# A change to a kernel

A Trainium2 kernel in raw Bass. Each change is traced through the code before it is run; then its result is given, and at the end why.

## The inputs

From the reference program:

~~~python
kernel_name = 'mk_dlrm_tower_d1_rec_r8_34af9f'
~~~

The reference program's inputs, by name, type and shape:

~~~text
dense_ctx: float32 [512, 16]
ids: int32 [512, 24]
tbl_0: float32 [125000, 16]
tbl_1: float32 [1000, 16]
tbl_2: float32 [125000, 16]
tbl_3: float32 [1000, 16]
tbl_4: float32 [125000, 16]
tbl_5: float32 [1000, 16]
tbl_6: float32 [12500, 16]
tbl_7: float32 [1000, 16]
tbl_8: float32 [1250, 16]
tbl_9: float32 [125000, 16]
tbl_10: float32 [1000, 16]
tbl_11: float32 [1000, 16]
tbl_12: float32 [12500, 16]
tbl_13: float32 [1250, 16]
tbl_14: float32 [1000, 16]
tbl_15: float32 [1000, 16]
tbl_16: float32 [1250, 16]
tbl_17: float32 [1000, 16]
tbl_18: float32 [125000, 16]
tbl_19: float32 [12500, 16]
tbl_20: float32 [125000, 16]
tbl_21: float32 [1000, 16]
tbl_22: float32 [1250, 16]
tbl_23: float32 [125000, 16]
W_top1: float32 [208, 512]
b_top1: float32 [512]
W_top2: float32 [512, 256]
b_top2: float32 [256]
W_top3: float32 [256, 1]
L0_rec_W0: float32 [576, 64]
L0_rec_W1: float32 [1536, 64]
L0_rec_W2: float32 [1536, 64]
~~~

## The kernel

This version passes the check below. Lines that stand in the diff are not repeated here, as marked.

~~~python
import concourse.bass as bass
from concourse import mybir
from contextlib import ExitStack
import numpy as np
F32 = mybir.dt.float32
BF16 = mybir.dt.bfloat16
I32 = mybir.dt.int32
ALU = mybir.AluOpType
ACT = mybir.ActivationFunctionType
# ... lines 10 to 25 stand in the diff
W0K = 6
# ... lines 27 to 47 stand in the diff
        w0p = sb("w0p", [PR, PT, H])
# ... lines 49 to 399 stand in the diff
    for m, (i, j) in enumerate(pairs):
        add[i, m] = add[j, m] = 1
        if i != j:
            fold[i * F + j, m] = fold[j * F + i, m] = 0.5
        else:
# ... lines 405 to 431 stand in the diff
    dlrm_tower(nc, args, out)
    r = run(nc, [arrays], core_ids=[0])
    return r.results[0]["out"]
~~~

## The check

Each version is built for the chip and then run in the instruction-level simulator with its race detector on. The run must end, and the outputs must be finite and agree with the reference within bounds. A version can fail by a data race, a semaphore race, a deadlock, NaN or inf, wrong values, a read of memory that it has not written, or a refusal by the build. The simulator fills memory that was never written with NaN and refuses most reads of bytes that still belong to an earlier tile.

## Change 1, to the kernel above

~~~diff
--- before.py
+++ after.py
@@ -10,16 +10,16 @@
 AX = mybir.AxisListType
 B, F, D, H = 512, 24, 16, 64
 PARTS = 3
-XP = PARTS * F
-TILE_B = 128
-TILES = B // TILE_B
 UNIT_B = 64
 UNITS = B // UNIT_B
 GB = 8
 GROUPS = UNIT_B // GB
 CG = GROUPS // 2
 CHUNK = CG * GB * D
+POS = 2 * CHUNK
 FH = F // 2
+TS = 4
+DS = (FH - TS) // 2
 PAIRS = F * (F + 1) // 2
 PT = 3
 PR = PAIRS // PT
@@ -27,21 +27,27 @@
 W0R = F * F // W0K
 GF = (FH + 1) * GB
 D_CTX, N1, N2 = 16, 512, 256
-C_PAIR, C_SPREAD, C_JOIN, C_EYE = 0, PAIRS, PAIRS + FH * 128, PAIRS + FH * 128 + F
-C_BF = C_EYE + 128
+M1, M2 = N1 // 128, N2 // 128
+C_PAIR, C_SPREAD = 0, PAIRS
+C_JOIN = C_SPREAD + TS * 128
+C_EYE = C_JOIN + F
+C_SEL = C_EYE + 64
 C_F32 = 128 + GB
+BATCHES = ((0, 6), (6, 2))
 def dlrm_tower(nc, a, out):
     ctx = ExitStack()
     with ctx:
         def sb(name, shape, dt=F32):
             return ctx.enter_context(nc.sbuf_tensor(name, shape, dt))
-        def ps(name):
-            return ctx.enter_context(nc.psum_tensor(name, [128, 512], F32))
+        def ps(name, cols=512):
+            return ctx.enter_context(nc.psum_tensor(name, [128, cols], F32))
         def sem(name):
             return ctx.enter_context(nc.semaphore(name))
-        ids = sb("ids_sb", [128, TILES, F], I32)
-        emb = sb("emb", [128, TILES, F * D])
-        cbf = sb("cbf", [128, C_BF], BF16)
+        ids = sb("ids_sb", [128, UNITS, FH], I32)
+        first_row = sb("first_row_sb", [128, FH], I32)
+        rows = sb("rows", [128, UNITS, FH], I32)
+        sel_f32 = sb("sel_f32", [128, C_SEL])
+        sel = sb("sel", [128, C_SEL], BF16)
         cf = sb("cf", [128, C_F32])
         fold = sb("fold", [W0R, W0K, PAIRS])
         w0 = sb("w0", [W0R, W0K, H])
@@ -49,351 +55,438 @@
         w1 = sb("w1", [128, FH, H])
         w2 = sb("w2", [128, FH, H])
         wt1a = sb("wt1a", [128, N1])
-        wt1b = sb("wt1b", [H + D_CTX, N1])
-        wt2 = sb("wt2", [128, N1 // 128, N2])
-        wt3 = sb("wt3", [128, N2 // 128])
-        b1 = sb("b1", [128, N1 // 128])
-        b2 = sb("b2", [128, N2 // 128])
-        rest1 = sb("rest1", [128, F * D])
-        xs = sb("xs", [128, D, XP], BF16)
-        xt = sb("xt", [XP, 2, GROUPS * 128], BF16)
+        wt1b = sb("wt1b", [128, N1])
+        wt1c = sb("wt1c", [D_CTX, N1])
+        wt2 = sb("wt2", [128, M1, N2])
+        wt3 = sb("wt3", [128, M2])
+        b1 = sb("b1", [128, M1])
+        b2 = sb("b2", [128, M2])
+        dense = sb("dense", [D_CTX, B])
+        emb = sb("emb", [128, 2, FH * D])
+        rest = sb("rest", [128, FH * D])
+        xs = sb("xs", [128, D, 64], BF16)
+        xt = sb("xt", [128, 2, POS], BF16)
+        xf = sb("xf", [F, POS])
+        xf_dram = nc.dram_tensor("xf_dram", (2, F, POS), F32, kind="Internal").ap()
+        xspread = sb("xspread", [128, FH - TS, POS])
         xdiag = sb("xdiag", [128, 2, GROUPS, F + 1, GB])
         sq = sb("sq", [PR, PT, 2, CHUNK])
-        x1 = sb("x1", [128, 2, 2, CHUNK])
-        prod = sb("prod", [128, 3, 2, CHUNK])
+        x1 = sb("x1", [128, 2, POS])
+        prod = sb("prod", [128, 3, POS])
         x2 = sb("x2", [128, CHUNK])
         x2t = sb("x2t", [128, CG, 128])
         gram = sb("gram", [128, UNITS * FH * UNIT_B])
         z12 = sb("z12", [128, B])
-        z3d = sb("z3d", [H + D_CTX, B])
-        h1 = sb("h1", [128, N1 // 128, B])
-        h2 = sb("h2", [128, N2 // 128, B])
+        z3 = sb("z3", [128, B])
+        h1 = sb("h1", [128, M1, B])
+        h2 = sb("h2", [128, M2, B])
         y = sb("y", [1, B])
-        spread_ps = [ps(f"spread{i}") for i in range(4)]
+        spread_ps = [ps(f"spread{i}", POS) for i in range(2)]
         x2_ps, x1_ps, pair_ps, misc = ps("x2_ps"), ps("x1_ps"), ps("pair_ps"), ps("misc")
         misc_bf = misc[:, :].bitcast(BF16)
-        ids_in, cbf_in, cf_in, w0_in, w1_in, w2_in = (sem(n) for n in (
-            "ids_in", "cbf_in", "cf_in", "w0_in", "w1_in", "w2_in"))
-        top_in, ctx_in, ones_in = sem("top_in"), sem("ctx_in"), sem("ones_in")
-        gathered = [sem(f"gathered{k}") for k in range(TILES)]
+        ids_in, rows_done, sel_in, sel_done, cf_in = (sem(n) for n in (
+            "ids_in", "rows_done", "sel_in", "sel_done", "cf_in"))
+        w0_in, w1_in, w2_in, top_in, pad_done, ones_done = (sem(n) for n in (
+            "w0_in", "w1_in", "w2_in", "top_in", "pad_done", "ones_done"))
+        gathered = [sem("gathered_even"), sem("gathered_odd")]
         split_step, split_done = sem("split_step"), sem("split_done")
         w0p_mm, w0p_done = sem("w0p_mm"), sem("w0p_done")
         xt_mm, xt_done = sem("xt_mm"), sem("xt_done")
+        xf_mm, xf_done, xf_stored = sem("xf_mm"), sem("xf_done"), sem("xf_stored")
+        spread_in = [sem("spread_in0"), sem("spread_in1")]
         join_mm, xdiag_done = sem("join_mm"), sem("xdiag_done")
         pair_mm, sq_done = sem("pair_mm"), sem("sq_done")
         x1_mm, x1_done, z1_done = sem("x1_mm"), sem("x1_done"), sem("z1_done")
         spread_mm, prod_done, x2_mm, x2_done = sem("spread_mm"), sem("prod_done"), sem("x2_mm"), sem("x2_done")
         x2t_mm, x2t_done = sem("x2t_mm"), sem("x2t_done")
         gram_mm, gram_done = sem("gram_mm"), sem("gram_done")
-        z3_mm, z3_done = sem("z3_mm"), sem("z3_done")
-        h1_mm, h1_act, h1_dve = sem("h1_mm"), sem("h1_act"), sem("h1_dve")
-        h2_mm, h2_act, h2_dve = sem("h2_mm"), sem("h2_act"), sem("h2_dve")
-        y_mm, y_done, stored = sem("y_mm"), sem("y_done"), sem("stored")
+        z3_mm, z3_done, h1_mm, h1_done = sem("z3_mm"), sem("z3_done"), sem("h1_mm"), sem("h1_done")
+        h2_mm, h2_done, y_mm, y_done, stored = (sem(n) for n in ("h2_mm", "h2_done", "y_mm", "y_done", "stored"))
         eye_f = cf[:, 0:128]
         block_mask = cf[:, 128:128 + GB]
+        first_pairs = [spread_ps[0][:, 0:512], spread_ps[0][:, 512:], spread_ps[1][:, 0:512],
+                       spread_ps[1][:, 512:], pair_ps[:, :], x2_ps[:, :]]
         block = ctx.enter_context(nc.Block())
+        def all_units(engine, unit):
+            unit(0, 0, True, False)
+            with engine.Fori(0, (UNITS - 2) // 2) as i:
+                for s in range(2):
+                    unit(2 * i + 1 + s, 1 - s, False, False)
+            unit(UNITS - 1, 1, False, True)
         @block.sync
         def _(sp):
-            sp.dma_start(ids[:, :, :], a["ids"].rearrange("(t p) f -> p t f", p=TILE_B)).then_inc(ids_in, 16)
+            by_half = a["ids"].rearrange("(u b) (q f) -> q b u f", b=UNIT_B, q=2)
+            for q in range(2):
+                sp.dma_start(ids[64 * q:64 * q + 64, :, :], by_half[q]).then_inc(ids_in, 16)
+            sp.dma_start(first_row[:, :], a["first_row"][:, :]).then_inc(ids_in, 16)
             sp.dma_start(fold[:, :, :], a["const_fold"].rearrange("(k p) n -> p k n", p=W0R)).then_inc(w0_in, 16)
             sp.dma_start(w0[:, :, :], a["L0_rec_W0"].rearrange("(k p) o -> p k o", p=W0R)).then_inc(w0_in, 16)
             sp.dma_start(cf[:, :], a["const_f32"][:, :]).then_inc(cf_in, 16)
             for w, name, got in ((w1, "L0_rec_W1", w1_in), (w2, "L0_rec_W2", w2_in)):
-                rows = a[name].rearrange("(q t h) o -> q h t o", q=2, t=FH)
+                by_step = a[name].rearrange("(q t h) o -> q h t o", q=2, t=FH)
                 for q in range(2):
-                    sp.dma_start(w[H * q:H * q + H, :, :], rows[q]).then_inc(got, 16)
-            sp.wait_ge(y_done, 1)
+                    sp.dma_start(w[H * q:H * q + H, :, :], by_step[q]).then_inc(got, 16)
+            def spread(v, half, is_first):
+                sp.wait_ge(xf_done, 2 * v + 2)
+                sp.dma_start(xf_dram[half], xf[:, :]).then_inc(xf_stored, 16)
+                sp.wait_ge(xf_stored, 16 * v + 16)
+                for s in range(2):
+                    if not is_first:
+                        sp.wait_ge(prod_done, FH * v - DS * (1 - s))
+                    for q in range(2):
+                        t0 = FH * q + TS + DS * s
+                        sp.dma_start(xspread[H * q:H * q + H, DS * s:DS * (s + 1), :],
+                                     xf_dram[half, t0:t0 + DS, :].unsqueeze(0).broadcast_to([H, DS, POS]),
+                                     ).then_inc(spread_in[s], 16)
+            def unit(u, half, is_first, is_last):
+                if not is_last:
+                    spread(u + 1, 1 - half, False)
+            spread(0, 0, True)
+            all_units(sp, unit)
+            sp.wait_ge(y_done, len(BATCHES))
             sp.dma_start(out.rearrange("b o -> o b"), y[:, :]).then_inc(stored, 16)
             sp.wait_ge(stored, 16)
         @block.gpsimd
         def _(pool):
-            for p in range(2):
-                if p == 0:
-                    pool.wait_ge(cf_in, 16)
-                for g in range(GROUPS):
-                    nc.gpsimd.tensor_copy(xdiag[:, p, g, F, :], block_mask).then_inc(ones_in, 1)
-            pool.wait_ge(ids_in, 16)
-            for k in range(TILES):
-                for f in range(F):
+            nc.gpsimd.memset(xs[:, :, PARTS * FH:], 0.0).then_inc(pad_done, 1)
+            pool.wait_ge(ids_in, 48)
+            nc.gpsimd.tensor_tensor(rows[:, :, :], ids[:, :, :],
+                                    first_row[:, :].unsqueeze(1).broadcast_to([128, UNITS, FH]),
+                                    ALU.add).then_inc(rows_done, 1)
+            pool.wait_ge(rows_done, 1)
+            for u in range(UNITS):
+                if u >= 2:
+                    pool.wait_ge(split_done, u - 1)
+                for f in range(FH):
                     nc.gpsimd.indirect_dma_start(
-                        out=emb[:, k, f * D:(f + 1) * D], out_offset=None, in_=a[f"tbl_{f}"][:, :],
-                        in_offset=bass.IndirectOffsetOnAxis(ap=ids[:, k, f:f + 1], axis=0),
-                    ).then_inc(gathered[k], 16)
+                        out=emb[:, u % 2, D * f:D * (f + 1)], out_offset=None, in_=a["tables"][:, :],
+                        in_offset=bass.IndirectOffsetOnAxis(ap=rows[:, u, f:f + 1], axis=0),
+                    ).then_inc(gathered[u % 2], 16)
         @block.tensor
         def _(pe):
-            def pair_sum(i, xt_half):
-                k, c = i // 2, i % 2
-                nc.tensor.matmul(pair_ps[0:PR, :], cbf[0:XP, C_PAIR + PR * k:C_PAIR + PR * (k + 1)],
-                                 xt[:, xt_half, CHUNK * c:CHUNK * (c + 1)], start=True, stop=True).then_inc(pair_mm, 1)
-            def spread(v, t, half):
+            def spread(t, half):
                 for c in range(2):
-                    nc.tensor.matmul(spread_ps[2 * (t % 2) + c][:, :],
-                                     cbf[0:XP, C_SPREAD + 128 * t:C_SPREAD + 128 * (t + 1)],
-                                     xt[:, half, CHUNK * c:CHUNK * (c + 1)], start=True, stop=True).then_inc(spread_mm, 1)
-            def back(w, half, t, with_front, last_unit=False):
+                    last = nc.tensor.matmul(spread_ps[t % 2][:, CHUNK * c:CHUNK * (c + 1)],
+                                            sel[:, C_SPREAD + 128 * t:C_SPREAD + 128 * (t + 1)],
+                                            xt[:, half, CHUNK * c:CHUNK * (c + 1)], start=True, stop=True)
+                last.then_inc(spread_mm, 1)
+            def back(w, half, t, front_next, own_bank=None):
                 if t == 0:
                     pe.wait_ge(x2_done, w + 1)
-                    pe.wait_ge(xdiag_done, w + 1)
-                    if not last_unit:
-                        pe.wait_ge(xdiag_done, w + 2)
+                    pe.wait_ge(xdiag_done, w + 2 if own_bank is None else UNITS)
                     for g in range(CG):
                         last = nc.tensor.transpose(misc[:, 128 * g:128 * (g + 1)], x2[:, 128 * g:128 * (g + 1)], eye_f)
                     last.then_inc(x2t_mm, 1)
-                if t in (2, 4):
-                    c = (t - 2) // 2
+                if t in (4, 6):
+                    c = (t - 4) // 2
                     pe.wait_ge(x2t_done, w + 1)
-                    if c == 0 and with_front:
-                        pe.wait_ge(xt_done, w + 3)
-                    if c == 1:
+                    if c == 0 and front_next:
+                        pe.wait_ge(xf_done, 2 * w + 6)
+                    if c == 1 and own_bank is None:
                         pe.wait_ge(gram_done, 2 * w + 1)
+                    sums = own_bank if c == 1 and own_bank is not None else misc
                     for g in range(CG):
                         for q in range(2):
-                            n = (FH + q) * GB
                             last = nc.tensor.matmul(
-                                misc[H * q:H * q + H, GF * g:GF * g + n], x2t[:, g, H * c:H * c + H],
+                                sums[H * q:H * q + H, GF * g:GF * g + (FH + q) * GB], x2t[:, g, H * c:H * c + H],
                                 xdiag[:, half, CG * c + g, FH * q:FH * q + FH + q, :].rearrange("p f b -> p (f b)"),
                                 start=True, stop=True)
                     last.then_inc(gram_mm, 1)
-            def front(v, half, rows, t, behind):
-                if t == 1:
-                    if behind:
-                        pe.wait_ge(x2t_done, v - 1)
-                    elif v > 0:
-                        pe.wait_ge(xdiag_done, v)
+            def front_waits(v, is_first, behind):
+                pe.wait_ge(split_done, v + 1)
+                if behind:
+                    pe.wait_ge(x2t_done, v - 1)
+                elif not is_first:
+                    pe.wait_ge(xdiag_done, v)
+            def front(v, half, t, is_first, behind):
+                if t == 2:
                     for d in range(D):
-                        last = nc.tensor.transpose(misc_bf[0:XP, UNIT_B * d:UNIT_B * (d + 1)], xs[rows:rows + UNIT_B, d, :],
-                                                   cbf[rows:rows + UNIT_B, C_EYE + rows:C_EYE + rows + UNIT_B])
+                        for q in range(2):
+                            last = nc.tensor.transpose(misc_bf[64 * q:64 * q + 64, UNIT_B * d:UNIT_B * (d + 1)],
+                                                       xs[64 * q:64 * q + 64, d, :],
+                                                       sel[64 * q:64 * q + 64, C_EYE:C_EYE + 64])
                     last.then_inc(xt_mm, 1)
-                if t == 2:
+                if t == 3:
                     pe.wait_ge(xt_done, v + 1)
-                if 2 <= t <= 7:
-                    i = t - 2
-                    if i or behind or not isinstance(v, int) or v > 0:
+                    for c in range(2):
+                        last = nc.tensor.matmul(misc[64 * c:64 * c + F, :], sel[:, C_JOIN:C_JOIN + F],
+                                                xt[:, half, CHUNK * c:CHUNK * (c + 1)], start=True, stop=True)
+                    last.then_inc(xf_mm, 1)
+                if 3 <= t <= 8:
+                    i = t - 3
+                    if not is_first:
                         pe.wait_ge(sq_done, 6 * v + i)
-                    pair_sum(i, half)
-                if t == 5:
+                    k, c = i // 2, i % 2
+                    nc.tensor.matmul((first_pairs[i] if is_first else pair_ps)[0:PR, :],
+                                     sel[:, C_PAIR + PR * k:C_PAIR + PR * (k + 1)],
+                                     xt[:, half, CHUNK * c:CHUNK * (c + 1)], start=True, stop=True).then_inc(pair_mm, 1)
+                if t == 7:
+                    pe.wait_ge(xf_done, 2 * v + 2)
                     if behind:
                         pe.wait_ge(gram_done, 2 * v - 2)
                     for g in range(GROUPS):
                         last = nc.tensor.matmul(misc[:, F * g:F * (g + 1)], xt[:, half, 128 * g:128 * (g + 1)],
-                                                cbf[0:XP, C_JOIN:C_JOIN + F], start=True, stop=True)
+                                                sel[:, C_JOIN:C_JOIN + F], start=True, stop=True)
                     last.then_inc(join_mm, 1)
-                if t in (5, 7, 9):
-                    k = (t - 5) // 2
+                if t in (6, 8, 9):
+                    k = (6, 8, 9).index(t)
                     pe.wait_ge(sq_done, 6 * v + 2 * k + 2)
-                    if k == 0 and not (isinstance(v, int) and v == 0):
+                    if k == 0 and not is_first:
                         pe.wait_ge(x1_done, 4 * v)
                     for c in range(2):
                         last = nc.tensor.matmul(x1_ps[H * c:H * c + H, :], w0p[:, k, :], sq[:, k, c, :],
                                                 start=(k == 0), stop=(k == PT - 1))
                     if k == PT - 1:
                         last.then_inc(x1_mm, 1)
+            g_all = gram[:, :].rearrange("p (u f b) -> p f u b", f=FH, b=UNIT_B)
+            def mlp(n, step):
+                u0, un = BATCHES[n]
+                cols = slice(UNIT_B * u0, UNIT_B * (u0 + un))
+                width = UNIT_B * un
+                hidden = [spread_ps[m // 2][:, CHUNK * (m % 2):CHUNK * (m % 2) + width] for m in range(M1)]
+                if step == 0:
+                    pe.wait_ge(gram_done, 2 * (u0 + un))
+                    pe.wait_ge(x1_done, 4 * UNITS)
+                    for t in range(0, FH, 2):
+                        for s in range(2):
+                            last = nc.tensor.matmul(x1_ps[H * s:H * s + H, 0:width], w2[:, t + s, :],
+                                                    g_all[:, t + s, u0:u0 + un, :], start=(t == 0), stop=(t == FH - 2))
+                    last.then_inc(z3_mm, 1)
+                if step == 1:
+                    pe.wait_ge(z1_done, u0 + un)
+                    for m in range(M1):
+                        nc.tensor.matmul(hidden[m], wt1c[:, 128 * m:128 * (m + 1)], dense[:, cols], start=True, stop=False)
+                        nc.tensor.matmul(hidden[m], wt1a[:, 128 * m:128 * (m + 1)], z12[:, cols], start=False, stop=False)
+                if step == 2:
+                    pe.wait_ge(z3_done, n + 1)
+                    for m in range(M1):
+                        nc.tensor.matmul(hidden[m], wt1b[:, 128 * m:128 * (m + 1)], z3[:, cols], start=False,
+                                         stop=True).then_inc(h1_mm, 1)
+                if step == 3:
+                    for k in range(M1):
+                        pe.wait_ge(h1_done, M1 * n + k + 1)
+                        for m in range(M2):
+                            last = nc.tensor.matmul((pair_ps, x1_ps)[m][:, 0:width], wt2[:, k, 128 * m:128 * (m + 1)],
+                                                    h1[:, k, cols], start=(k == 0), stop=(k == M1 - 1))
+                            if k == M1 - 1:
+                                last.then_inc(h2_mm, 1)
+                if step == 4:
+                    if n == 0:
+                        pe.wait_ge(gram_done, 2 * (UNITS - 1))
+                    for k in range(M2):
+                        pe.wait_ge(h2_done, M2 * n + k + 1)
+                        last = nc.tensor.matmul(misc[0:1, 0:width], wt3[:, k:k + 1], h2[:, k, cols],
+                                                start=(k == 0), stop=(k == M2 - 1))
+                    last.then_inc(y_mm, 1)
             def unit(u, half, is_first, is_last):
                 for t in range(FH):
                     n = FH * u + t
-                    pe.wait_ge(prod_done, 2 * n + 2)
-                    if t == FH - 2 and not is_last:
+                    if t == 2 and not is_last:
+                        front_waits(u + 1, False, not is_first)
+                    pe.wait_ge(prod_done, n + 1)
+                    if t + 2 < TS:
+                        spread(t + 2, half)
+                    if t >= FH - 2 and not is_last:
                         pe.wait_ge(xt_done, u + 2)
-                    if t < FH - 2:
-                        spread(u, t + 2, half)
-                    elif not is_last:
-                        spread(u + 1, t + 2 - FH, 1 - half)
+                        spread(t + 2 - FH, 1 - half)
                     if t == 0 and not is_first:
                         pe.wait_ge(x2_done, u)
                     for c in range(2):
-                        last = nc.tensor.matmul(x2_ps[H * c:H * c + H, :], w1[:, t, :], prod[:, t % 3, c, :],
+                        last = nc.tensor.matmul(x2_ps[H * c:H * c + H, :], w1[:, t, :],
+                                                prod[:, t % 3, CHUNK * c:CHUNK * (c + 1)],
                                                 start=(t == 0), stop=(t == FH - 1))
                     last.then_inc(x2_mm, 1)
                     if not is_first:
                         back(u - 1, 1 - half, t, not is_last)
                     if not is_last:
-                        if t == 1 and half == 1:
-                            pe.wait_ge(split_done, (u + 3) // 2)
-                        front(u + 1, 1 - half, UNIT_B * (1 - half), t, not is_first)
+                        front(u + 1, 1 - half, t, False, not is_first)
+                    elif t in MLP_STEPS:
+                        mlp(0, MLP_STEPS.index(t))
             pe.wait_ge(w0_in, 32)
             for k in range(PT):
                 for r in range(W0K):
                     last = nc.tensor.matmul(misc[0:PR, H * k:H * (k + 1)], fold[:, r, PR * k:PR * (k + 1)], w0[:, r, :],
                                             start=(r == 0), stop=(r == W0K - 1))
             last.then_inc(w0p_mm, 1)
-            pe.wait_ge(cbf_in, 16)
+            pe.wait_ge(sel_done, 1)
             pe.wait_ge(cf_in, 16)
-            pe.wait_ge(ones_in, 2 * GROUPS)
+            pe.wait_ge(ones_done, 2)
+            pe.wait_ge(pad_done, 1)
             pe.wait_ge(w0p_done, 1)
-            pe.wait_ge(split_done, 1)
+            front_waits(0, True, False)
             for t in range(10):
-                front(0, 0, 0, t, False)
+                front(0, 0, t, True, False)
             pe.wait_ge(w1_in, 32)
             for t in range(2):
-                spread(0, t, 0)
-            for u in range(UNITS):
-                unit(u, u % 2, u == 0, u == UNITS - 1)
-            for t in range(5):
-                back(UNITS - 1, (UNITS - 1) % 2, t, False, True)
+                spread(t, 0)
             pe.wait_ge(w2_in, 32)
-            pe.wait_ge(gram_done, 2 * UNITS)
-            pe.wait_ge(x1_done, 4 * UNITS)
-            g_all = gram[:, :].rearrange("p (u f b) -> p f u b", f=FH, b=UNIT_B)
-            for t in range(FH):
-                for s in range(2):
-                    last = nc.tensor.matmul(x1_ps[H * s:H * s + H, 0:B // 2], w2[:, t, :],
-                                            g_all[:, t, UNITS // 2 * s:UNITS // 2 * (s + 1), :],
-                                            start=(t == 0), stop=(t == FH - 1))
-            last.then_inc(z3_mm, 1)
-            pe.wait_ge(top_in, 16 * 6)
-            pe.wait_ge(ctx_in, 32)
-            pe.wait_ge(z1_done, UNITS)
-            for m in range(N1 // 128):
-                nc.tensor.matmul(spread_ps[m][:, :], wt1a[:, 128 * m:128 * (m + 1)], z12[:, :], start=True, stop=False)
-            pe.wait_ge(z3_done, 2)
-            for m in range(N1 // 128):
-                nc.tensor.matmul(spread_ps[m][:, :], wt1b[:, 128 * m:128 * (m + 1)], z3d[:, :], start=False,
-                                 stop=True).then_inc(h1_mm, 1)
-            h2_ps = (x2_ps, pair_ps)
-            for k in range(N1 // 128):
-                pe.wait_ge((h1_act, h1_dve)[k % 2], k // 2 + 1)
-                for m in range(N2 // 128):
-                    last = nc.tensor.matmul(h2_ps[m][:, :], wt2[:, k, 128 * m:128 * (m + 1)], h1[:, k, :],
-                                            start=(k == 0), stop=(k == N1 // 128 - 1))
-                    if k == N1 // 128 - 1:
-                        last.then_inc(h2_mm, 1)
-            for k in range(N2 // 128):
-                pe.wait_ge((h2_act, h2_dve)[k % 2], 1)
-                last = nc.tensor.matmul(misc[0:1, :], wt3[:, k:k + 1], h2[:, k, :], start=(k == 0), stop=(k == N2 // 128 - 1))
-            last.then_inc(y_mm, 1)
+            pe.wait_ge(top_in, 16 * 9)
+            all_units(pe, unit)
+            pe.wait_ge(y_done, 1)
+            for t in (0, 4, 6):
+                back(UNITS - 1, (UNITS - 1) % 2, t, False, pair_ps)
+            for step in range(5):
+                mlp(1, step)
         @block.scalar
         def _(act):
-            act.dma_start(cbf[:, :], a["const_bf16"][:, :]).then_inc(cbf_in, 16)
-            act.dma_start(wt1a[:, :], a["W_top1"][0:128, :]).then_inc(top_in, 16)
-            act.dma_start(wt1b[0:H, :], a["W_top1"][128:128 + H, :]).then_inc(top_in, 16)
-            act.dma_start(wt1b[H:H + D_CTX, :], a["W_top1"][128 + H:, :]).then_inc(top_in, 16)
-            act.dma_start(wt2[:, :, :], a["W_top2"].rearrange("(k p) n -> p k n", p=128)).then_inc(top_in, 16)
-            act.dma_start(wt3[:, :], a["W_top3"][:, :]).then_inc(top_in, 16)
-            act.dma_start(b1[:, :], a["b_top1"][:, :]).then_inc(top_in, 16)
-            act.dma_start(b2[:, :], a["b_top2"][:, :]).then_inc(ctx_in, 16)
-            act.dma_start(z3d[H:H + D_CTX, :], a["dense_t"][:, :]).then_inc(ctx_in, 16)
+            act.dma_start(sel_f32[:, :], a["const_sel"][:, :]).then_inc(sel_in, 16)
+            for dst, src in ((wt1a[:, :], a["W_top1"][0:128, :]), (wt1b[0:H, :], a["W_top1"][128:128 + H, :]),
+                             (wt1b[H:2 * H, :], a["W_top1"][128:128 + H, :]), (wt1c[:, :], a["W_top1"][128 + H:, :]),
+                             (wt2[:, :, :], a["W_top2"].rearrange("(k p) n -> p k n", p=128)), (wt3[:, :], a["W_top3"][:, :]),
+                             (b1[:, :], a["b_top1"][:, :]), (b2[:, :], a["b_top2"][:, :]), (dense[:, :], a["dense_t"][:, :])):
+                act.dma_start(dst, src).then_inc(top_in, 16)
             def copy(o, i):
                 return nc.scalar.activation(o, i, ACT.Copy)
             def x2_copy(w):
                 act.wait_ge(x2_mm, FH * (w + 1))
                 copy(x2[:, :], x2_ps[:, :]).then_inc(x2_done, 1)
-            def back(w, t):
+            def back(w, t, own_bank=None):
                 if t == 0:
                     act.wait_ge(x2t_mm, w + 1)
                     copy(x2t[:, :, :].rearrange("p g m -> p (g m)"), misc[:, :]).then_inc(x2t_done, 1)
-                if t in (2, 4):
-                    c = (t - 2) // 2
+                if t in (4, 6):
+                    c = (t - 4) // 2
                     act.wait_ge(gram_mm, 2 * w + c + 1)
-                    sums = misc[:, 0:CG * GF].rearrange("p (g f b) -> p g f b", g=CG, b=GB)
-                    here = gram[:, bass.ds(w * FH * UNIT_B, FH * UNIT_B)]
+                    bank = own_bank if c == 1 and own_bank is not None else misc
+                    sums = bank[:, 0:CG * GF].rearrange("p (g f b) -> p g f b", g=CG, b=GB)
+                    here = gram[:, bass.ds(w * (FH * UNIT_B), FH * UNIT_B)]
                     here = here.rearrange("p (f c g b) -> p c g f b", f=FH, c=2, g=CG)
                     copy(here[:, c], sums[:, :, 0:FH, :])
                     zs = z12[H:2 * H, bass.ds(w * UNIT_B + c * CG * GB, CG * GB)]
                     copy(zs.rearrange("p (g b) -> p g b", g=CG), sums[H:2 * H, :, FH, :]).then_inc(gram_done, 1)
-            def front(v, half, t):
-                if t == 1:
+            def front(v, half, t, is_first):
+                if t == 2:
                     act.wait_ge(xt_mm, v + 1)
                     copy(xt[:, half, :].rearrange("p (g d b) -> p g d b", g=GROUPS, d=D),
-                         misc_bf[0:XP, :].rearrange("p (d g b) -> p g d b", d=D, g=GROUPS)).then_inc(xt_done, 1)
-                if 2 <= t <= 7:
-                    i = t - 2
-                    if i == 0 and not (isinstance(v, int) and v == 0):
+                         misc_bf.rearrange("p (d g b) -> p g d b", d=D, g=GROUPS)).then_inc(xt_done, 1)
+                if t == 3 and not is_first:
+                    act.wait_ge(xf_stored, 16 * v)
+                    act.wait_ge(xf_mm, v + 1)
+                    for c in range(2):
+                        copy(xf[:, CHUNK * c:CHUNK * (c + 1)], misc[64 * c:64 * c + F, :]).then_inc(xf_done, 1)
+                if 3 <= t <= 8:
+                    i = t - 3
+                    if i == 0 and not is_first:
                         act.wait_ge(x1_mm, v)
                     act.wait_ge(pair_mm, 6 * v + i + 1)
-                    nc.scalar.activation(sq[:, i // 2, i % 2, :], pair_ps[0:PR, :], ACT.Square).then_inc(sq_done, 1)
+                    nc.scalar.activation(sq[:, i // 2, i % 2, :], (first_pairs[i] if is_first else pair_ps)[0:PR, :],
+                                         ACT.Square).then_inc(sq_done, 1)
                 if t == 9:
                     act.wait_ge(x1_mm, v + 1)
-                    for c in range(2):
+                    for c in range(1 if is_first else 2):
                         for q in range(2):
-                            copy(x1[H * q:H * q + H, half, c, :], x1_ps[H * c:H * c + H, :]).then_inc(x1_done, 1)
+                            copy(x1[H * q:H * q + H, half, CHUNK * c:CHUNK * (c + 1)],
+                                 x1_ps[H * c:H * c + H, :]).then_inc(x1_done, 1)
+            def mlp(n, step):
+                u0, un = BATCHES[n]
+                cols = slice(UNIT_B * u0, UNIT_B * (u0 + un))
+                width = UNIT_B * un
+                if step == 0:
+                    act.wait_ge(z3_mm, n + 1)
+                    copy(z3[:, cols], x1_ps[:, 0:width]).then_inc(z3_done, 1)
+                if step == 2:
+                    for m in range(M1):
+                        act.wait_ge(h1_mm, M1 * n + m + 1)
+                        hidden = spread_ps[m // 2][:, CHUNK * (m % 2):CHUNK * (m % 2) + width]
+                        nc.scalar.activation(h1[:, m, cols], hidden, ACT.Relu, bias=b1[:, m:m + 1]).then_inc(h1_done, 1)
+                if step == 3:
+                    for m in range(M2):
+                        act.wait_ge(h2_mm, M2 * n + m + 1)
+                        nc.scalar.activation(h2[:, m, cols], (pair_ps, x1_ps)[m][:, 0:width], ACT.Relu,
+                                             bias=b2[:, m:m + 1]).then_inc(h2_done, 1)
+                if step == 4:
+                    act.wait_ge(y_mm, n + 1)
+                    copy(y[:, cols], misc[0:1, 0:width]).then_inc(y_done, 1)
+            def unit(u, half, is_first, is_last):
+                if not is_first:
+                    x2_copy(u - 1)
+                for t in range(FH):
+                    if not is_first:
+                        back(u - 1, t)
+                    if not is_last:
+                        front(u + 1, 1 - half, t, False)
+                    elif t in MLP_STEPS:
+                        mlp(0, MLP_STEPS.index(t))
             act.wait_ge(w0p_mm, 1)
             copy(w0p[:, :, :].rearrange("p k o -> p (k o)"), misc[0:PR, 0:PT * H]).then_inc(w0p_done, 1)
             for t in range(10):
-                front(0, 0, t)
-            for u in range(UNITS):
-                if u > 0:
-                    x2_copy(u - 1)
-                for t in range(FH):
-                    if u > 0:
-                        back(u - 1, t)
-                    if u < UNITS - 1:
-                        front(u + 1, (u + 1) % 2, t)
+                front(0, 0, t, True)
+            act.wait_ge(top_in, 16 * 9)
+            all_units(act, unit)
             x2_copy(UNITS - 1)
-            for t in range(5):
-                back(UNITS - 1, t)
-            act.wait_ge(z3_mm, 1)
-            for s in range(2):
-                copy(z3d[0:H, B // 2 * s:B // 2 * (s + 1)], x1_ps[H * s:H * s + H, 0:B // 2]).then_inc(z3_done, 1)
-            act.wait_ge(top_in, 16 * 6)
-            act.wait_ge(ctx_in, 32)
-            for m in (0, 2):
-                act.wait_ge(h1_mm, m + 1)
-                nc.scalar.activation(h1[:, m, :], spread_ps[m][:, :], ACT.Relu, bias=b1[:, m:m + 1]).then_inc(h1_act, 1)
-            act.wait_ge(h2_mm, 1)
-            nc.scalar.activation(h2[:, 0, :], x2_ps[:, :], ACT.Relu, bias=b2[:, 0:1]).then_inc(h2_act, 1)
-            act.wait_ge(y_mm, 1)
-            copy(y[:, :], misc[0:1, :]).then_inc(y_done, 1)
+            for t in (0, 4, 6):
+                back(UNITS - 1, t, pair_ps)
+            for step in (0, 2, 3, 4):
+                mlp(1, step)
         @block.vector
         def _(dve):
-            def split(k, step):
-                parts = xs[:, :, :].rearrange("p d (s f) -> p s f d", s=PARTS)
-                x = emb[:, k, :].rearrange("p (f d) -> p f d", d=D)
-                r = rest1[:, :].rearrange("p (f d) -> p f d", d=D)
+            def split(v, half, step):
+                parts = xs[:, :, 0:PARTS * FH].rearrange("p d (s f) -> p s f d", s=PARTS)
+                x = emb[:, half, :].rearrange("p (f d) -> p f d", d=D)
+                r = rest[:, :].rearrange("p (f d) -> p f d", d=D)
                 if step == 0:
-                    dve.wait_ge(gathered[k], 16 * F)
+                    dve.wait_ge(gathered[half], 8 * FH * (v - half) + 16 * FH)
                     nc.vector.tensor_copy(parts[:, 0], x).then_inc(split_step, 1)
                 if step == 1:
-                    dve.wait_ge(split_step, 3 * k + 1)
+                    dve.wait_ge(split_step, 3 * v + 1)
                     nc.vector.tensor_tensor(r, x, parts[:, 0], ALU.subtract).then_inc(split_step, 1)
                 if step == 2:
-                    dve.wait_ge(split_step, 3 * k + 2)
+                    dve.wait_ge(split_step, 3 * v + 2)
                     nc.vector.tensor_copy(parts[:, 1], r).then_inc(split_step, 1)
                 if step == 3:
-                    dve.wait_ge(split_step, 3 * k + 3)
+                    dve.wait_ge(split_step, 3 * v + 3)
                     nc.vector.tensor_tensor(parts[:, 2], r, parts[:, 1], ALU.subtract).then_inc(split_done, 1)
-            def front(v, half, t):
-                if t == 7:
-                    dve.wait_ge(join_mm, v + 1)
-                    shape = [128, GROUPS, F, GB]
-                    x = misc[:, 0:GROUPS * F].rearrange("p (g f) -> p g f", g=GROUPS)
-                    nc.vector.tensor_tensor(xdiag[:, half, :, 0:F, :], x.unsqueeze(3).broadcast_to(shape),
-                                            block_mask.unsqueeze(1).unsqueeze(1).broadcast_to(shape),
-                                            ALU.mult).then_inc(xdiag_done, 1)
+            def diagonal(v, half):
+                dve.wait_ge(join_mm, v + 1)
+                shape = [128, GROUPS, F, GB]
+                x = misc[:, 0:GROUPS * F].rearrange("p (g f) -> p g f", g=GROUPS)
+                nc.vector.tensor_tensor(xdiag[:, half, :, 0:F, :], x.unsqueeze(3).broadcast_to(shape),
+                                        block_mask.unsqueeze(1).unsqueeze(1).broadcast_to(shape),
+                                        ALU.mult).then_inc(xdiag_done, 1)
             def sum_x1(u, half):
                 here = z12[0:H, bass.ds(u * UNIT_B, UNIT_B)].rearrange("p (g b) -> p g b", g=GROUPS)
-                nc.vector.tensor_reduce(here, x1[0:H, half, :, :].rearrange("p c (g d b) -> p (c g) b d", g=CG, d=D),
+                nc.vector.tensor_reduce(here, x1[0:H, half, :].rearrange("p (g d b) -> p g b d", g=GROUPS, d=D),
                                         AX.X, ALU.add).then_inc(z1_done, 1)
+            def product(u, half, t, is_first):
+                if t == 0:
+                    dve.wait_ge(x1_done, 4 * u + 4)
+                if t < TS:
+                    dve.wait_ge(spread_mm, TS * u + t + 1)
+                    x = spread_ps[t % 2][:, :]
+                else:
+                    dve.wait_ge(spread_in[(t - TS) // DS], 32 * u + 32)
+                    x = xspread[:, t - TS, :]
+                if t >= 3 or not is_first:
+                    dve.wait_ge(x2_mm, FH * u + t - 2)
+                nc.vector.tensor_tensor(prod[:, t % 3, :], x, x1[:, half, :], ALU.mult).then_inc(prod_done, 1)
+            def unit(u, half, is_first, is_last):
+                for t in range(FH):
+                    product(u, half, t, is_first)
+                    if t < 2 and not is_last:
+                        split(u + 1, 1 - half, 2 * t)
+                        split(u + 1, 1 - half, 2 * t + 1)
+                    if t == 2:
+                        sum_x1(u, half)
+                    if t == 8 and not is_last:
+                        diagonal(u + 1, 1 - half)
+            dve.wait_ge(sel_in, 16)
+            nc.vector.tensor_copy(sel[:, :], sel_f32[:, :]).then_inc(sel_done, 1)
+            dve.wait_ge(cf_in, 16)
+            for p in range(2):
+                nc.vector.tensor_copy(xdiag[:, p, :, F, :],
+                                      block_mask.unsqueeze(1).broadcast_to([128, GROUPS, GB])).then_inc(ones_done, 1)
             for s in range(4):
-                split(0, s)
-            dve.wait_ge(cf_in, 16)
-            for t in range(11):
-                front(0, 0, t)
-            for u in range(UNITS):
-                for t in range(FH):
-                    n = FH * u + t
-                    if t == 0:
-                        dve.wait_ge(x1_done, 4 * (u + 1))
-                    for c in range(2):
-                        dve.wait_ge(spread_mm, 2 * n + c + 1)
-                        if n >= 3:
-                            dve.wait_ge(x2_mm, n - 2)
-                        nc.vector.tensor_tensor(prod[:, t % 3, c, :], spread_ps[2 * (t % 2) + c][:, :],
-                                                x1[:, u % 2, c, :], ALU.mult).then_inc(prod_done, 1)
-                    if t == 2:
-                        sum_x1(u, u % 2)
-                    if u < UNITS - 1:
-                        front(u + 1, (u + 1) % 2, t)
-                    if u % 2 == 0 and u // 2 + 1 < TILES and t >= FH - 4:
-                        split(u // 2 + 1, t - (FH - 4))
-            for m in (1, 3):
-                dve.wait_ge(h1_mm, m + 1)
-                nc.vector.tensor_scalar(h1[:, m, :], spread_ps[m][:, :], b1[:, m:m + 1], 0.0, ALU.add,
-                                        ALU.max).then_inc(h1_dve, 1)
-            dve.wait_ge(ctx_in, 32)
-            dve.wait_ge(h2_mm, 2)
-            nc.vector.tensor_scalar(h2[:, 1, :], pair_ps[:, :], b2[:, 1:2], 0.0, ALU.add, ALU.max).then_inc(h2_dve, 1)
+                split(0, 0, s)
+            dve.wait_ge(xf_mm, 1)
+            for c in range(2):
+                nc.vector.tensor_copy(xf[:, CHUNK * c:CHUNK * (c + 1)], misc[64 * c:64 * c + F, :]).then_inc(xf_done, 1)
+            diagonal(0, 0)
+            dve.wait_ge(x1_mm, 1)
+            for q in range(2):
+                nc.vector.tensor_copy(x1[H * q:H * q + H, 0, CHUNK:], x1_ps[H:2 * H, :]).then_inc(x1_done, 1)
+            all_units(dve, unit)
+MLP_STEPS = (7, 8, 9, 10, 11)
 def constants():
-    import ml_dtypes
     pairs = [(i, j) for i in range(F) for j in range(i, F)]
     fold = np.zeros((F * F, PAIRS), np.float32)
     add = np.zeros((F, PAIRS), np.float32)
@@ -405,27 +498,31 @@
             fold[i * F:(i + 1) * F, m] = -0.5
             fold[i::F, m] = -0.5
             fold[i * F + i, m] = 1
-    spread = np.zeros((F, FH, 128), np.float32)
-    for t in range(FH):
+    spread = np.zeros((F, TS, 128), np.float32)
+    for t in range(TS):
         spread[t, t, 0:H] = spread[t + FH, t, H:] = 1
-    const_bf16 = np.zeros((128, C_BF), np.float32)
-    const_bf16[0:XP, C_PAIR:C_SPREAD] = np.tile(add, (PARTS, 1))
-    const_bf16[0:XP, C_SPREAD:C_JOIN] = np.tile(spread.reshape(F, -1), (PARTS, 1))
-    const_bf16[0:XP, C_JOIN:C_EYE] = np.tile(np.eye(F, dtype=np.float32), (PARTS, 1))
-    const_bf16[:, C_EYE:] = np.eye(128)
+    by_feature = np.concatenate([add, spread.reshape(F, -1), np.eye(F, dtype=np.float32)], axis=1)
+    sel = np.zeros((128, C_SEL), np.float32)
+    for q in range(2):
+        sel[64 * q:64 * q + PARTS * FH, 0:C_EYE] = np.tile(by_feature[FH * q:FH * q + FH], (PARTS, 1))
+        sel[64 * q:64 * q + 64, C_EYE:] = np.eye(64)
     const_f32 = np.zeros((128, C_F32), np.float32)
     const_f32[:, 0:128] = np.eye(128)
     const_f32[:, 128:] = np.tile(np.eye(GB), (D, 1))
-    return fold, const_bf16.astype(ml_dtypes.bfloat16), const_f32
+    return fold, sel, const_f32
 def kernel(**inputs):
     import concourse.bacc as bacc
     from concourse.bass_utils import run_bass_kernel_spmd as run
     nc = bacc.Bacc("TRN2", target_bir_lowering=False, num_devices=1)
-    arrays = {n: np.ascontiguousarray(x) for n, x in inputs.items() if n != "dense_ctx"}
-    arrays["dense_t"] = np.ascontiguousarray(np.asarray(inputs["dense_ctx"]).T)
+    arrays = {n: np.ascontiguousarray(x) for n, x in inputs.items()}
+    arrays["dense_t"] = np.ascontiguousarray(arrays.pop("dense_ctx").T)
+    tables = [arrays.pop(f"tbl_{f}") for f in range(F)]
+    first = np.cumsum([0] + [t.shape[0] for t in tables[:-1]]).astype(np.int32)
+    arrays["tables"] = np.concatenate(tables, axis=0)
+    arrays["first_row"] = np.repeat(first.reshape(2, FH), UNIT_B, axis=0)
     for name in ("W_top3", "b_top1", "b_top2"):
         arrays[name] = np.ascontiguousarray(arrays[name].reshape(-1, 128).T)
-    arrays["const_fold"], arrays["const_bf16"], arrays["const_f32"] = constants()
+    arrays["const_fold"], arrays["const_sel"], arrays["const_f32"] = constants()
     args = {n: nc.dram_tensor(n, x.shape, mybir.dt.from_np(x.dtype), kind="ExternalInput").ap()
             for n, x in arrays.items()}
     out = nc.dram_tensor("out", (B, 1), F32, kind="ExternalOutput").ap()
~~~

### Trace

1. The diff in order.
 - Constants: `TS=4`, `DS=4`, `POS=1024`; `C_SEL=300+512+24+64=900`; `BATCHES` of 6 and 2 units.
 - Buffers: `sel`, `rows`, `xf`, DRAM `xf_dram`, `xspread`, `wt1c`, `dense`, `z3`; smaller `emb` and `xs`; two-bank `spread_ps` tiles.
 - Semaphores: `gathered` by parity, `xf_done`, `xf_stored`, `spread_in[s]`, merged `h1_done`/`h2_done`.
 - `all_units`: unit 0, a `Fori` over units 1 to 6, unit 7.
 - SP: a store of `xf` and broadcast loads.
 - Pool: row addition and gathers per unit.
 - PE, ACT, DVE: a new schedule of `misc`, parallel first pairs, MLP in two batches.
 - Host: concatenated tables, `first_row`, `const_sel`.

2. Does memory fit? In bytes per partition: ids, constants and weights reach 34,728 with `dense`; `emb`, `rest`, `xs`, `xt`, `xf` bring 47,272; `xspread` 80,040; `xdiag` 92,840; `sq` 105,128; `x1`, `prod` 125,608; `x2`, `x2t`, `gram` 154,280; the remainder 172,712. That is far below roughly 208 KiB. PSUM is 2×4 KiB plus 4×2 KiB, exactly eight banks. Each spread matmul writes 512 columns, one bank.

3. Gathers. The ids view gives partition `64q+b`, and `first_row` is repeated 64 times per half, so `rows` matches. Pool waits for all 48 counts, then for `rows_done`. The skill's GPSIMD page makes an all-int32 add exact. Can unit 2 fill unit 0's count on `gathered[0]`? Pool waits `split_done >= 1` first, and split 0 waited for 192. For v=2 the wait is `8*12*2+192=384`; for v=7, `8*12*6+192=768`. Both are full totals with no other DMA of that parity in flight. The same wait protects `emb`.

4. `xs` and its padding. Pool clears columns 36 to 63, DVE writes 0 to 35, and PE waits `pad_done` and `split_done`. Is `xs` overwritten while transposed? `split(u+1)` follows `product(u,0)`, which waits `x1_done >= 4u+4`; that comes after front(u)'s transposes. Closed. Each half has 36 live rows at 64q, and `sel` is zero elsewhere, so padding contributes zero. A transpose writes 64 bf16 columns, 16×64 filling one 2 KiB bank in even aligned runs.

5. Those transposes alternate row tiles (0 and 64) into one bank. Is this a collision? Their outputs are partitions 0–63 and 64–127, different quadrants. The skill's PSUM page measures an error for different row tiles in one bank × quadrant, which this is not, though it also quotes a guide forbidding the same bank at once. This remains a residual risk, not a shown fault.

6. First front. Pair sums go to six banks: four spread banks, `pair_ps`, `x2_ps`. No waits are needed between them. ACT squares each; PE waits `sq_done >= 6` at t=9 before spread or x2 writes. DVE copies `misc` into `xf`, and the join waits `xf_done >= 2` at t=7. ACT reads `x1_ps[0:64]` while DVE reads `x1_ps[64:128]`: same bank, different quadrants, which the PSUM page measures clean. ACT and DVE give two `x1_done` each, and the first waits need the full 4.

7. `misc` in a middle unit, u=3, v=4.
 - t=0: transposes of x2 wait `x2_done 3`, `xdiag_done 4`.
 - t=2: bf16 transposes wait `x2t_done >= 3`.
 - t=3: the `xf` matmuls wait `xt_done 5`, writing partitions 0–23 and 64–87.
 - t=4: gram c=0 waits `xf_done >= 2*2+6=10`, exactly unit 4's second copy.
 - t=6: gram c=1 waits `gram_done 5`.
 - t=7: join waits `xf_done 10`, `gram_done 6`.
 - t=8: DVE diagonal gives `xdiag_done 5`, needed by the next t=0.
 Every reader is awaited before the next writer. For u=0, `front_waits(1)` waits `xdiag_done >= 1`; also closed.

8. The DRAM route. ACT rewrites `xf` after `xf_stored >= 16v`. SP stores after `xf_done >= 2v+2`, then waits the full `16v+16` before loading, as the DMA page requires. Slots for t=4..7 wait `prod_done >= 12v-4`, slots t=8..11 wait `12v`. For v=1 these are 8 and 12, exact. DVE waits `32u+32`, both halves. Can v+1's DMA fill v's count? Its issue needs products that already waited that count. Can `xf_dram[half]` be rewritten while v's loads read? v+2's `xf_done` follows ACT's `x2_copy(v)`, which follows all products of v. Closed.

9. Does this cycle? SP's s=1 wait for v=1 needs product 11 of unit 0; that needs only v=0 loads. `spread(1)` s=0 is issued before it. ACT's t=3 wait needs the previous store only, which SP reaches after products one unit older. PE t=10 and 11 issue the next spreads after `xt_done u+2`, satisfied at ACT t=2. `spread_mm` counts four per unit: unit 1 first needs 5, given at t=10 of unit 0.

10. Double buffers. `prod[t%3]` waits `x2_mm >= 12u+t-2`, the matmul three earlier; 12 is divisible by 3. `xdiag[half]` is rewritten after join t=7, later on PE than gram t=6. Spread bank t%2 is rewritten after `prod_done n+1`. The `Fori` gives units 1,2 | 3,4 | 5,6 with halves 1,0, so unit 7 has half 1. Registers appear only in waits and `bass.ds`; Python branches use flags. Whether the builder takes each such expression is not shown.

11. MLP batch 0 in unit 7. Step 0 waits `gram_done 12`, `x1_done 32`. Even t sums go to rows 0–63, odd to 64–127, separate zero regions; duplicated `wt1b` adds them. Spread banks are idle after t=3 and step 1 is at t=8. Step 3 uses `pair_ps` and `x1_ps`, the latter after `z3_done`. Step 4 writes `misc` after `gram_done 14`. ACT runs steps at the same t, so each wait is reached.

12. Batch 1. `y_done 1` precedes the `misc` transposes and implies h2's reads of `pair_ps` are over. Gram c=1 goes to `pair_ps`; step 0's `gram_done 16` precedes its reuse. `h1_done` waits 5..8, `h2_done` 3 and 4, `z3_done` 2 and `z1_done` 8 match totals. Nine DMAs give `top_in 144`. SP waits `y_done 2`, covering all 512 outputs.

13. Values. `sel` selects pairs and spreads by feature half with three bf16 parts, as before. Features TS onward come from `xf`: rows 4..11 for q=0 and 16..23 for q=1, matching w1's (q t h) order. The DVE copies cross partitions 64 to 0 at quadrant starts.

14. No fault follows from the printed lines. The riskiest new access is the `xspread`/`xf_dram` reuse, closed by `sp.wait_ge(prod_done, FH * v - DS * (1 - s))` and the `xf_stored` wait. What remains is builder acceptance of the loop expressions and the row-tile transposes. The forecast is a pass.

Verdict before the run: it passes the check (chance of passing: 77 in 100).

### Result

The version passed the check.

## Why change 1 passed

A near version failed with a semaphore race:

~~~text
SemaphoreRace: DVE (I-1530) waits for semaphore $111 gathered >= 192, which can be met by Pool (I-142) (incremented it to 16), Pool (I-145) (incremented it to 32), Pool (I-148) (incremented it to 48), Pool (I-151) (incremented it to 64), Pool (I-154) (incremented it to 80), Pool (I-157) (incremented it to 96), Pool (I-160) (incremented it to 112), Pool (I-163) (incremented it to 128), Pool (I-166) (incremented it to 144), Pool (I-169) (incremented it to 160), Pool (I-172) (incremented it to 176), Pool (I-175) (incremented it to 192) and also by Pool (I-184) (incremented it to 240), Pool (I-187) (incremented it to 256), Pool (I-190) (incremented it to 272), Pool (I-193) (incremented it to 288 [cut]
~~~

From that version to this one (the hunks that bear on the fault; 15 others are left out):

~~~diff
--- before.py
+++ after.py
@@ -63,5 +63,5 @@
         b2 = sb("b2", [128, M2])
         dense = sb("dense", [D_CTX, B])
-        emb = sb("emb", [128, UNITS * FH * D])
+        emb = sb("emb", [128, 2, FH * D])
         rest = sb("rest", [128, FH * D])
         xs = sb("xs", [128, D, 64], BF16)
@@ -89,5 +89,6 @@
         w0_in, w1_in, w2_in, top_in, pad_done, ones_done = (sem(n) for n in (
             "w0_in", "w1_in", "w2_in", "top_in", "pad_done", "ones_done"))
-        gathered, split_step, split_done = sem("gathered"), sem("split_step"), sem("split_done")
+        gathered = [sem("gathered_even"), sem("gathered_odd")]
+        split_step, split_done = sem("split_step"), sem("split_done")
         w0p_mm, w0p_done = sem("w0p_mm"), sem("w0p_done")
         xt_mm, xt_done = sem("xt_mm"), sem("xt_done")
@@ -149,12 +150,17 @@
         def _(pool):
             nc.gpsimd.memset(xs[:, :, PARTS * FH:], 0.0).then_inc(pad_done, 1)
+            pool.wait_ge(ids_in, 48)
+            nc.gpsimd.tensor_tensor(rows[:, :, :], ids[:, :, :],
+                                    first_row[:, :].unsqueeze(1).broadcast_to([128, UNITS, FH]),
+                                    ALU.add).then_inc(rows_done, 1)
             pool.wait_ge(rows_done, 1)
             for u in range(UNITS):
+                if u >= 2:
+                    pool.wait_ge(split_done, u - 1)
                 for f in range(FH):
-                    at = u * FH + f
                     nc.gpsimd.indirect_dma_start(
-                        out=emb[:, D * at:D * (at + 1)], out_offset=None, in_=a["tables"][:, :],
-                        in_offset=bass.IndirectOffsetOnAxis(ap=rows[:, at:at + 1], axis=0),
-                    ).then_inc(gathered, 16)
+                        out=emb[:, u % 2, D * f:D * (f + 1)], out_offset=None, in_=a["tables"][:, :],
+                        in_offset=bass.IndirectOffsetOnAxis(ap=rows[:, u, f:f + 1], axis=0),
+                    ).then_inc(gathered[u % 2], 16)
         @block.tensor
         def _(pe):
@@ -411,10 +421,10 @@
         @block.vector
         def _(dve):
-            def split(v, step):
+            def split(v, half, step):
                 parts = xs[:, :, 0:PARTS * FH].rearrange("p d (s f) -> p s f d", s=PARTS)
-                x = emb[:, bass.ds(v * (FH * D), FH * D)].rearrange("p (f d) -> p f d", d=D)
+                x = emb[:, half, :].rearrange("p (f d) -> p f d", d=D)
                 r = rest[:, :].rearrange("p (f d) -> p f d", d=D)
                 if step == 0:
-                    dve.wait_ge(gathered, 16 * FH * v + 16 * FH)
+                    dve.wait_ge(gathered[half], 8 * FH * (v - half) + 16 * FH)
                     nc.vector.tensor_copy(parts[:, 0], x).then_inc(split_step, 1)
                 if step == 1:
@@ -454,14 +464,10 @@
                     product(u, half, t, is_first)
                     if t < 2 and not is_last:
-                        split(u + 1, 2 * t)
-                        split(u + 1, 2 * t + 1)
+                        split(u + 1, 1 - half, 2 * t)
+                        split(u + 1, 1 - half, 2 * t + 1)
                     if t == 2:
                         sum_x1(u, half)
-                    if t == 7 and not is_last:
+                    if t == 8 and not is_last:
                         diagonal(u + 1, 1 - half)
-            dve.wait_ge(ids_in, 48)
-            nc.vector.tensor_tensor(rows[:, :].rearrange("p (u f) -> p u f", f=FH), ids[:, :, :],
-                                    first_row[:, :].unsqueeze(1).broadcast_to([128, UNITS, FH]),
-                                    ALU.add).then_inc(rows_done, 1)
             dve.wait_ge(sel_in, 16)
             nc.vector.tensor_copy(sel[:, :], sel_f32[:, :]).then_inc(sel_done, 1)
@@ -471,5 +477,5 @@
                                       block_mask.unsqueeze(1).broadcast_to([128, GROUPS, GB])).then_inc(ones_done, 1)
             for s in range(4):
-                split(0, s)
+                split(0, 0, s)
             dve.wait_ge(xf_mm, 1)
             for c in range(2):
~~~

The easiest place to break is the count on the gathers. Each unit issues 12 indirect DMAs adding 16 each, so unit 0 is complete at 192.

The near version used one `gathered` for every unit, with nothing holding unit 1's gathers back. Its DVE wait `dve.wait_ge(gathered, 16 * FH * v + 16 * FH)` asks 192 for v=0. The message says I-142 to I-175, twelve instructions, can meet it, and also I-184 (to 240) and later ones. Those counts exceed 192, so these are later gathers. The rule comes from the message, and the skill's DMA page agrees: when DMAs in flight share one semaphore, a later one's increments can fill an earlier one's count.

This version has `gathered_even` and `gathered_odd`, so unit 1 cannot feed unit 0's wait. Unit 2 shares unit 0's semaphore, but `pool.wait_ge(split_done, u - 1)` holds it until split 0, which waited for 192, is finished. The same line protects the two-slot `emb`. The thresholds match: v=2 gives 384, v=7 gives 768, the total of four units per parity. The kernel before the change had one semaphore per tile, `gathered[k]`, each waited at its full 16 * 24 = 384.

The trace in hindsight. The forecast was right. Step 3 decided it: it asked whether unit 2 could fill unit 0's count and closed that with `split_done`.
Step 9, "products one unit older", holds only through `xf_done`: for v=4, ACT works in unit 3, and the store of v=3 waits `xf_done >= 8`, which follows PE's wait for 28 products, in unit 2. SP's own last product wait before that store, in `spread(2, ...)`, is 24, the end of unit 1. The conclusion stands.
Step 4, "`sel` is zero elsewhere", is false for the columns from `C_EYE`, an identity over all 64 rows of each half; the summing columns are zero there.
The pass settles builder acceptance of the loop expressions (step 10). It settles nothing on the chip about the row-tile transposes of step 5.

To carry over. When per-unit DMA streams share a completion semaphore, check that no later unit's DMA on it is issued before the earlier unit's full count has been reached, by parity semaphores plus an issue wait such as `split_done`.
